# A change to a kernel

A Trainium2 kernel in raw Bass. Each change is traced through the code before it is run; then its result is given, and at the end why.

## The inputs

From the reference program:

~~~python
kernel_name = 'mk_gnn_preln_d2_gnn_r16_5bac3f'
~~~

The reference program's inputs, by name, type and shape:

~~~text
x: float32 [3125, 64]
src: int32 [103125]
dst: int32 [103125]
edge_attr_64: float32 [103125, 64]
node_vec1: float32 [3125, 1]
node_vec1_n2: float32 [3125, 1]
L0_gnn_W1l: float32 [64, 320]
L0_gnn_b1l: float32 [320]
L0_gnn_W1r: float32 [64, 320]
L0_gnn_b1r: float32 [320]
L0_gnn_att1: float32 [5, 64]
L0_gnn_bias1: float32 [64]
L0_gnn_W2l: float32 [64, 320]
L0_gnn_b2l: float32 [320]
L0_gnn_W2r: float32 [64, 320]
L0_gnn_b2r: float32 [320]
L0_gnn_att2: float32 [5, 64]
L0_gnn_bias2: float32 [64]
L0_gnn_Wfc: float32 [64, 64]
L0_gnn_bfc: float32 [64]
L1_gnn_ps_w: float32 [1, 64]
~~~

## The kernel

This version passes the check below. Parts that the changes do not touch are left out, as marked.

~~~python
from contextlib import ExitStack
import numpy as np
import concourse.bass as bass
from concourse import mybir
P = 128
N = 3125
E = 103125
F = 64
H = 5
HF = H * F
WN = 25
W = N // WN
# ... lines 13 to 18 stand in the diff
ROWP = ROW + 1
ZQ = [P, P, ZC - 2 * P]
# ... lines 21 to 23 left out
U = 4
S = 6
# ... lines 26 to 33 left out
KX = 3 * WN
KO = KX + 1
BIG = 1.0e30
# ... lines 37 to 42 left out
AX = mybir.AxisListType
# ... lines 44 to 52 left out
def shape_constants():
# ... lines 54 to 56 left out
    def put(name, value):
        c, w = at[name]
        a[:, c:c + w] = value
    head = np.arange(HW)[None, :] // WN
    node = np.arange(HW)[None, :] % WN
    put("ident", p == np.arange(P)[None, :])
    put("before", p < np.arange(P)[None, :])
# ... lines 64 to 73 stand in the diff
    return a
def build_program(nc, x, src, dst, edge_attr, node_vec1, node_vec1_n2,
# ... lines 76 to 81 left out
    def sb(name, shape, dt=F32):
        return ctx.enter_context(nc.sbuf_tensor(name, shape, dt))
    def sem(name):
        return ctx.enter_context(nc.semaphore(name))
    def dram(name, shape, dt=F32):
        return nc.dram_tensor(name, shape, dt).ap()
    with ctx:
        gat_rows = [dram(f"gat_rows{l}", [N, ROWP]) for l in range(2)]
        dst_rows = [dram(f"dst_rows{l}", [W + 1, KX, ZC], BF16) for l in range(2)]
# ... lines 91 to 98 left out
        def const(name, rows=P):
            c, w = at[name]
            return cst[0:rows, c:c + w]
# ... lines 102 to 107 stand in the diff
        att_mat = sb("att_mat", [P, 2, 3, HW])
        bias_tmp = sb("bias_tmp", [F + 1, HF])
        lin_tmp = sb("lin_tmp", [F + 1, HF])
        lin_sum = sb("lin_sum", [F + 1, H])
        bl_cols = sb("bl_cols", [F, 2, H])
        bias_col = sb("bias_col", [F, 2])
        out_bias = sb("out_bias", [F, 2])
# ... lines 115 to 117 left out
        early_b = sb("early_b", [P, S * U * ROWP])
# ... lines 119 to 146 left out
        xs = sb("xs", [CN, NC, F])
        xc_buf, xq_buf = sb("xc_buf", [P, NC * F]), sb("xq_buf", [P, NC * F])
        xc = xc_buf[0:CN, :].rearrange("p (c f) -> p c f", f=F)
        xq = xq_buf[0:CN, :].rearrange("p (c f) -> p c f", f=F)
        st = sb("st", [CN, 4, NC])
# ... lines 152 to 163 stand in the diff
        mean_T = sb("mean_T", [F, 5, HW])
        neg_max = sb("neg_max", [HW, W + 1])
        acc = acc_buf[0:HW, :].rearrange("p (w f) -> p w f", f=F + 1)
        acc2 = early_a[0:WN, :].rearrange("p (w f) -> p w f", f=F)
        resid = early_b[0:WN, 0:W * F].rearrange("p (w f) -> p w f", f=F)
# ... lines 169 to 185 left out
        scale = sb("scale", [HW, 2, U])
# ... lines 187 to 190 left out
        oh2 = sb("oh2", [P, U, WN])
        gate = sb("gate", [P, 2, U, WN])
        ps = ctx.enter_context(nc.psum_tensor("ps", [P, 8, 512], F32))
        loaded, phase = sem("loaded"), sem("phase")
        zeroed, weights_done = sem("zeroed"), sem("weights_done")
        counted, prefix_done, picked = sem("counted"), sem("prefix_done"), sem("picked")
        expanded, moved, expandedT, tab_ready, tab_stored = (
# ... lines 198 to 208 stand in the diff
                      "max_done1", "state_done0", "state_done1", "state_done2", "state_done3",
                      "nm_done0", "nm_done1", "p_half_done", "p_done", "scale_done", "p_turned", "p_e_done",
                      "sum_done", "acc_done0", "acc_done1", "acc_done2", "acc_done3"]
        es = {n: sem(n) for n in edge_names}
        gate_names = ["idx2_done", "prod_done", "pre_done", "pa_done", "oh2_done", "gate_done",
                      "sum2_done", "acc2_done0", "acc2_done1", "acc2_done2", "acc2_done3"]
        gs = {n: sem(n) for n in gate_names}
        gathered = [sem(f"gathered{u}") for u in range(S)]
        rel_loaded = [sem(f"rel_loaded{u}") for u in range(S)]
        dst_loaded = [sem(f"dst_loaded{u}") for u in range(S)]
        gathered2 = [sem(f"gathered2_{u}") for u in range(S)]
        ea_loaded = [sem(f"ea_loaded{u}") for u in range(S)]
        held_sp, held_pool, held_pe = sem("held_sp"), sem("held_pool"), sem("held_pe")
        final_done, feat_done, out_stored = sem("final_done"), sem("feat_done"), sem("out_stored")
        feat_stored, resid_loaded = sem("feat_stored"), sem("resid_loaded")
# ... lines 224 to 227 left out
        def hold(eng, semaphore, value):
            eng.wait_ge(semaphore, value)
            eng.sem_inc(held[eng], 1)
        def barrier(eng, n):
            eng.drain().then_inc(phase, 1)
            eng.wait_ge(phase, 5 * n)
        def logit_bank(u, hh):
            return (3, 4, 7)[(2 * u + hh) % 3]
        def window_regs(eng, engine_type, table, col, top):
            _, regs = nc.values_load_multi_w_load_instructions(
# ... lines 238 to 240 left out
        def edge_rounds(eng, layer, per_round, body):
            R = n_rounds(eng)
            with eng.Fori(0, R) as r:
                m_round = eng.snap((r + layer * R) * NIT + 1)
                per_round(r, eng.snap(m_round * S))
                def at_body(q):
                    m = eng.snap(m_round + q)
                    return q, eng.snap(m * S), m
                body(*at_body(0), True, False)
# ... lines 250 to 255 stand in the diff
            held[sp] = held_sp
            def load(dst_ap, src_ap):
                n_loads[0] += 16
                with nc.allow_non_contiguous_dma(reason="small weights and columns"):
                    sp.dma_start(dst_ap, src_ap).then_inc(loaded, 16)
# ... lines 261 to 290 left out
            for l in range(2):
                sp.dma_start(dst_rows[l][W], zero_rows[:, :]).then_inc(zero_stored, 16)
# ... lines 293 to 295 left out
            with sp.Fori(0, R) as r:
                hold(sp, tab_ready, r + 1)
                one = bass.ds(r, 1)
# ... lines 299 to 301 left out
                sp.dma_start(first_tab[one], first_o[:, :]).then_inc(tab_stored, 16)
                sp.dma_start(relT_tab[one].rearrange("a (g p) e -> (a p) g e", p=IP),
# ... lines 304 to 326 stand in the diff
                    ap = tab[one]
                    sp.dma_start(buf[:, :], ap.rearrange("a p i -> (a p) i") if len(ap.shape) == 3 else ap
                                 ).then_inc(tab_loaded[g], 16)
                hold(sp, tab_loaded[g], (r + 1) * (16 * len(bufs)))
            def edges(l):
                def per_round(r, k):
                    hold(sp, es["acc_done3"], k)
                    load_table(l, r, ((src_s, src_tab), (win_s, win_tab)))
                    cur[0] = r
                def body(q, k, m, is_first, is_last):
                    for u in range(S):
                        col = q * ITER + u * U
                        wins = window_regs(sp, mybir.EngineType.SP, win_s, col, W)
                        hold(sp, es["oh_done"], k + (u - S + 1))
                        sp.dma_start(rel_b[:, u, :],
                                     relT_tab[bass.ds(cur[0], 1), bass.ds(col, U), :].rearrange(
                                         "a i e -> (a i e)").partition_broadcast(KO)
                                     ).then_inc(rel_loaded[u], 16)
                        hold(sp, es["z_done2"], k + (u - S + 1))
                        for j in range(U):
                            sp.dma_start(dst_w[0:KX, u, j, :],
                                         dst_rows[l][bass.ds(wins[j], 1)].rearrange("a k z -> (a k) z")
                                         ).then_inc(dst_loaded[u], 16)
# ... lines 350 to 368 stand in the diff
            def body2(q, k, m, is_first, is_last):
                for u in range(S):
                    col = q * ITER + u * U
                    firsts = window_regs(sp, mybir.EngineType.SP, first_s, col, LAST)
                    hold(sp, gs["pre_done"], k + (u - S + 1))
                    for j in range(U):
                        sp.dma_start(ea[:, u, j, :], edge_attr[bass.ds(firsts[j], P), :]
# ... lines 376 to 378 left out
            sp.dma_start(out.rearrange("(w n) f -> n w f", n=WN), acc2[:, 0:W, :]).then_inc(out_stored, 16)
            sp.wait_ge(out_stored, 16)
        @block.gpsimd
        def _(pool):
            held[pool] = held_pool
            for s in list(es.values()) + list(gs.values()):
                pool.sem_inc(s, S)
            for ns in node_sem:
                for s in ns.values():
                    pool.sem_inc(s, 1)
            pool.wait_ge(counted, 2)
            barrier(pool, 1)
            def gathers(target, table, width, sems, done, used):
                def body(q, k, m, is_first, is_last):
                    for u in range(S):
                        pool.wait_ge(used, k + (u - S + 1))
                        hold(pool, done, k + (u + 1))
                        for j in range(U):
                            pool.indirect_dma_start(
                                out=target[:, u, j, :], out_offset=None, in_=table,
                                in_offset=bass.IndirectOffsetOnAxis(ap=idx[:, u, j:j + 1], axis=0)
# ... lines 400 to 411 stand in the diff
        def _(act):
            def root(n):
                act.wait_ge(var_done, n)
                act.activation(st[:, 2, :], st[:, 1, :], ACT.Sqrt).then_inc(sd_done, 1)
# ... lines 416 to 437 stand in the diff
                    act.copy(idx[:, u % S, :], src_s[:, bass.ds(table_col, U)]).then_inc(es["idx_done"], 1)
                def per_round(r, k):
                    act.wait_ge(tab_loaded[l], (r + 1) * 32)
                    for u in range(AHEAD):
                        make_idx(k, u, u * U)
                def exps(k, u, hh):
                    b = u % 2
                    act.wait_ge(es[f"nm_done{hh}"], k + (u + 1))
                    act.wait_ge(es["p_turned"], k + (u - 1))
                    for j in (2 * hh, 2 * hh + 1):
                        i = act.activation(p_T[:, b, j, :], ps[0:HW, logit_bank(u, hh), (j % 2) * P:(j % 2 + 1) * P], ACT.Exp,
                                           bias=nm[:, b, j:j + 1])
                    if hh == 0:
                        i.then_inc(es["p_half_done"], 1)
                    else:
                        i.then_inc(es["p_done"], 1)
                        act.wait_ge(es["acc_done3"], k + (u - 1))
                        act.activation(scale[:, b, :], dm[:, b, :], ACT.Exp).then_inc(es["scale_done"], 1)
                def copy_p(k, u):
                    act.wait_ge(es["p_turned"], k + (u + 1))
                    act.wait_ge(es["sum_done"], k + u)
                    act.copy(p_e[:, :, :].rearrange("p j k -> p (j k)"), ps[:, 5, 0:U * HW]
                             ).then_inc(es["p_e_done"], 1)
                def body(q, k, m, is_first, is_last):
                    for u in range(S + 2 if is_last else S):
                        b = u % 2
                        if u < S:
                            act.wait_ge(es["logit_done1"], k + (u - 1))
                            for z in range(2):
                                act.wait_ge(es[f"z_done{z}"], k + (u + 1))
                                act.activation(relu[:, b, z, :], ps[:, z, :], ACT.Relu
                                               ).then_inc(es[f"relu_done{z}"], 1)
                        if not (is_first and u < 2):
                            exps(k, u - 2, 1)
                            copy_p(k, u - 2)
                        if not (is_first and u < 1) and u <= S:
                            exps(k, u - 1, 0)
# ... lines 475 to 505 stand in the diff
            def per_round2(r, k):
# ... lines 507 to 509 left out
            def body2(q, k, m, is_first, is_last):
# ... lines 511 to 518 left out
        def _(pe):
            held[pe] = held_pe
            mm = pe.matmul
            ident = const("ident")
            def turn(o, i, rows_, start=True, stop=True):
                return mm(o, i, cst[0:rows_, at["ident"][0]:at["ident"][0] + rows_], start=start, stop=stop,
                          is_transpose=True)
# ... lines 526 to 528 left out
            mm(ps[:, 1, 0:1], const("ones"), cum[:, TC - 1:TC], start=True, stop=True).then_inc(prefix_done, 1)
            pe.wait_ge(counted, 2)
            R = n_rounds(pe)
            with pe.Fori(0, R) as r:
                for t in range(TC):
                    pe.wait_ge(picked, r * TC + (t + 1))
                    for a, lhs in enumerate((src_f[:, t, :], dst_f[:, t, 0:P], win_base[:, t, :],
                                             cst[:, at["tile_col"][0] + t:at["tile_col"][0] + t + 1])):
                        for hh in range(2):
                            m = mm(ps[0:P if a < 3 else 1, 2 * a + hh, 0:HALF], lhs,
# ... lines 539 to 541 left out
                for g in range(IG):
                    for t in range(TC):
                        m = mm(ps[0:IP, g // 3, (g % 3) * (P + 1):(g % 3 + 1) * (P + 1)],
# ... lines 545 to 577 stand in the diff
                    pe.wait_ge(dst_loaded[u], m_ * (16 * U))
# ... lines 579 to 616 left out
                def body(q, k, m, is_first, is_last):
                    for u in range(S + 2 if is_last else S):
                        lag1 = not (is_first and u < 1) and u <= S
                        lag2 = not (is_first and u < 2)
                        if u < S:
                            z_step(k, m, u)
                        if lag1:
                            logits(k, u - 1, 0)
                        if lag2:
                            turn_p(k, u - 2)
                        if lag1:
                            logits(k, u - 1, 1)
# ... lines 629 to 663 stand in the diff
                    pe.wait_ge(gathered2[u], m * (16 * U))
                    pe.wait_ge(gs["gate_done"], k + (u + 1))
                    pe.wait_ge(gs["acc2_done3"], k + (u - 1))
                    for j in range(U):
                        i = mm(ps[0:WN, b, j * F:(j + 1) * F], gate[:, b, j, :], feat_g[:, u, j, :],
# ... lines 669 to 672 left out
        def _(dve):
            TT, TS, STT, CP = dve.tensor_tensor, dve.tensor_scalar, dve.scalar_tensor_tensor, dve.tensor_copy
            def settle():
                dve.drain()
            dve.memset(src_i[:, TC - 1, :], 0)
            dve.memset(dst_i[:, TC - 1, :], -1)
# ... lines 679 to 686 stand in the diff
            dve.wait_ge(loaded, n_loads[0])
            CP(dst_f[:, :, 0:P], dst_i[:, :, :])
            CP(src_f[:, :, :], src_i[:, :, :])
            settle()
            TS(dst_y[:, :, :], dst_f[:, :, 0:P], 0.0, 1.0e6, ALU.is_lt, ALU.mult)
            dve.tensor_reduce(ext[:, 1, :], dst_f[:, :, 0:P], AX.X, ALU.max)
# ... lines 693 to 793 left out
            for l in range(2):
                TT(att_mat[:, l, 2, :], att_mat[:, l, 2, :], const("linsel"), ALU.add)
                STT(out_bias[:, l:l + 1], out_bias[:, l:l + 1], 1.0 / H, bias_col[:, l:l + 1], ALU.mult, ALU.add)
                for w_ext in (wl_ext, wr_ext):
                    TT(lin_tmp[:, :], w_ext[:, l, 0:HF], att_row[0:F + 1, l, :], ALU.mult)
                    settle()
                    dve.tensor_reduce(lin_sum[:, :], lin_tmp[:, :].rearrange("p (h f) -> p h f", h=H), AX.X, ALU.add)
                    settle()
# ... lines 802 to 810 stand in the diff
                TS(st[:, 0, :], st[:, 0, :], 1.0 / F, None, ALU.mult)
                settle()
                TT(xc[:, :, :], xs[:, :, :], st[:, 0, :].unsqueeze(2).to_broadcast([CN, NC, F]), ALU.subtract)
                settle()
                TT(xq[:, :, :], xc[:, :, :], xc[:, :, :], ALU.mult)
                settle()
                dve.tensor_reduce(st[:, 0, :], xq[:, :, :], AX.X, ALU.add)
                settle()
                TS(st[:, 1, :], st[:, 0, :], 1.0 / F, EPS, ALU.mult, ALU.add).then_inc(var_done, 1)
# ... lines 820 to 860 stand in the diff
                    dve.wait_ge(es["logit_done1"], k + (u - 2))
                    TS(oh[:, u % 3, :], rel_b[:, u % S, :], const("slot", KO), None, ALU.is_equal
                       ).then_inc(es["oh_done"], 1)
                def relu_last(k, u):
# ... lines 865 to 867 left out
                    TS(relu[0:n, u % 2, 2, :], ps[0:n, 2, :], 0.0, None, ALU.max).then_inc(es["relu_done2"], 1)
                def maxima(k, u, hh, wins):
# ... lines 870 to 877 left out
                    for j in (2 * hh, 2 * hh + 1):
# ... lines 879 to 885 left out
                        TT(state, m, state, ALU.min).then_inc(es[f"state_done{j}"], 1)
                def take_sums(k, u, wins):
                    dve.wait_ge(es["sum_done"], k + (u + 1))
                    dve.wait_ge(es["scale_done"], k + (u + 1))
                    for j in range(U):
                        a = acc[:, bass.ds(wins[j], 1), :].rearrange("p a f -> p (a f)")
                        dve.wait_ge(es[f"acc_done{(j - 1) % U}"], k + (u if j == 0 else u + 1))
                        STT(a, a, scale[:, u % 2, j:j + 1], ps[0:HW, 6, j * (F + 1):(j + 1) * (F + 1)],
                            ALU.mult, ALU.add).then_inc(es[f"acc_done{j}"], 1)
                def per_round(r, k):
                    dve.wait_ge(tab_loaded[l], (r + 1) * 32)
                def body(q, k, m, is_first, is_last):
                    col = q * ITER
                    if is_first:
                        one_hot(k, m, 0)
                        one_hot(k, m, 1)
                    wins = {}
                    for u in range(S + 2 if is_last else S):
                        lag1 = not (is_first and u < 1) and u <= S
                        lag2 = not (is_first and u < 2)
                        for v in (u - 2, u - 1):
                            if v not in wins and (not is_first or v >= 0) and v < S:
                                wins[v] = window_regs(dve, mybir.EngineType.DVE, win_s, col + v * U, W)
                        if u < S:
                            relu_last(k, u)
                        if lag1:
                            maxima(k, u - 1, 0, wins[u - 1])
                            maxima(k, u - 1, 1, wins[u - 1])
                        if lag2:
                            take_sums(k, u - 2, wins[u - 2])
                        if not (is_last and u + 2 >= S):
# ... lines 917 to 946 stand in the diff
            TT(xq[:, :, :], xc[:, :, :], st[:, 3, :].unsqueeze(2).to_broadcast([CN, NC, F]), ALU.mult)
            settle()
            TS(xq[:, :, :], xq[:, :, :], 0.0, None, ALU.max)
# ... lines 950 to 956 stand in the diff
                e = ea[:, u % S, :, :]
                TT(e, e, ps_row[:, :].unsqueeze(1).to_broadcast([P, U, F]), ALU.mult).then_inc(gs["prod_done"], 1)
                dve.wait_ge(gs["prod_done"], k + (u + 1))
                dve.tensor_reduce(pre[:, u % 2, :], e, AX.X, ALU.add).then_inc(gs["pre_done"], 1)
            def gates(k, u, col):
                TT(oh2[:, :, :], rel_s[:, bass.ds(col, U)].unsqueeze(2).to_broadcast([P, U, WN]),
# ... lines 963 to 967 left out
                TT(gate[:, u % 2, :, :], oh2[:, :, :], pa[:, u % 2, :].unsqueeze(2).to_broadcast([P, U, WN]),
                   ALU.mult).then_inc(gs["gate_done"], 1)
            def take_sums2(k, u, col):
                wins = window_regs(dve, mybir.EngineType.DVE, win_s, col, W)
                dve.wait_ge(gs["sum2_done"], k + (u + 1))
                for j in range(U):
                    a = acc2[:, bass.ds(wins[j], 1), :].rearrange("p a f -> p (a f)")
                    dve.wait_ge(gs[f"acc2_done{(j - 1) % U}"], k + (u if j == 0 else u + 1))
                    TT(a, a, ps[0:WN, u % 2, j * F:(j + 1) * F], ALU.add).then_inc(gs[f"acc2_done{j}"], 1)
# ... lines 977 to 994 left out
            TT(acc2[:, 0:W, :], acc2[:, 0:W, :], resid[:, :, :], ALU.add).then_inc(final_done, 1)
# ... lines 996 to 1012 left out
~~~

## The check

Each version is built for the chip and then run in the instruction-level simulator with its race detector on. The run must end, and the outputs must be finite and agree with the reference within bounds. A version can fail by a data race, a semaphore race, a deadlock, NaN or inf, wrong values, a read of memory that it has not written, or a refusal by the build. The simulator fills memory that was never written with NaN and refuses most reads of bytes that still belong to an earlier tile.

## Change 1, to the kernel above

~~~diff
--- before.py
+++ after.py
@@ -13,6 +13,7 @@
 HW = H * WN
 CN = 5 * WN
 NC = N // CN
+UC = 5
 LIN = 2 * H
 ZC = HF + LIN
 ROW = ZC + F + 1
@@ -64,10 +65,10 @@
     put("ones", 1.0)
     put("headmask", np.concatenate([(q * P + p) // F == head for q in range(3)], axis=1))
     put("linsel", 1.0 * (p - F == head) - 1.0 * (p - F - H == head))
-    put("outside", np.where((p < WN) & (p != node) | (p == KX), -BIG, 0.0))
+    put("outside", np.where((p % 3 == 0) & (p < KX) & (p // 3 != node) | (p == KX), -BIG, 0.0))
     put("nodesel", (p % WN == np.arange(WN)[None, :]) & (p < CN))
     put("winsel", p // WN == np.arange(5)[None, :])
-    put("slot", np.where(p < KX, p % WN, np.where(p == KX, WN, -7)))
+    put("slot", np.where(p <= KX, p // 3, -7))
     put("item_col", p + IP * np.arange(IG)[None, :])
     put("tile_col", p + P * np.arange(TC)[None, :])
     put("item_row", np.arange(ITEMS)[None, :])
@@ -102,6 +103,7 @@
         outside = sb("outside", [P, HW], BF16)
         wl_ext = sb("wl_ext", [F + 1, 2, ROW])
         wr_ext = sb("wr_ext", [F + 1, 2, ZC])
+        wlr_ext = sb("wlr_ext", [F + 1, 2, ZC])
         wfc_ext = sb("wfc_ext", [F + 1, F])
         att_row = sb("att_row", [P, 2, HF])
         att_col = sb("att_col", [P, 2, 3])
@@ -152,12 +154,13 @@
         cj = sb("cj", [CN, NC])
         ci = sb("ci", [WN, W])
         h_node = sb("h_node", [CN, F])
-        h_T = sb("h_T", [F + 1, CN])
-        row_o = sb("row_o", [CN, ROWP])
-        parts = sb("parts", [CN, 3, ZC], BF16)
+        h_T = sb("h_T", [F + 1, UC, CN])
+        row_o = early_b[0:CN, 0:UC * ROWP].rearrange("p (u k) -> p u k", u=UC)
+        parts = early_b[0:CN, UC * ROWP:UC * ROWP + UC * 3 * ZC // 2].bitcast(BF16).rearrange(
+            "p (u s z) -> p u s z", u=UC, s=3)
         rest = sb("rest", [CN, ZC])
         z_loop = sb("z_loop", [CN, HF])
-        s_loop = sb("s_loop", [CN, 3, H])
+        s_loop = sb("s_loop", [CN, 2, H])
         d_loop = sb("d_loop", [CN, H, WN])
         inv_l = sb("inv_l", [HW, 5])
         mean_x = sb("mean_x", [HW, 5, F])
@@ -198,11 +201,13 @@
             sem("expanded"), sem("moved"), sem("expandedT"), sem("tab_ready"), sem("tab_stored"))
         var_done, sd_done = sem("var_done"), sem("sd_done")
         zero_stored = sem("zero_stored")
-        node_names = ["h_node_done", "h_turned", "h_T_done", "proj_done", "row_done", "parts_done",
-                      "loop_spread", "loop_turned", "loop_done", "stored",
-                      "mean_done", "mean_turned", "mean_T_done", "mixed", "fc_done", "resid_done"]
-        node_sem = [{n: sem(f"{n}{g}") for n in node_names} for g in range(3)]
-        node_dma = [sem(f"node_dma{l}") for l in range(2)]
+        project_names = ["h_T_done", "proj_done", "row_done", "hi_done", "rest_done", "mid_done",
+                         "parts_done", "loop_spread", "loop_turned", "loop_done"]
+        mean_names = ["mean_done", "mean_turned", "mean_T_done", "mixed"]
+        node_names = [["h_node_done", "h_turned"] + project_names, mean_names + project_names,
+                      mean_names + ["h_T_done", "fc_done", "resid_done"]]
+        node_sem = [{n: sem(f"{n}{g}") for n in node_names[g]} for g in range(3)]
+        node_dma = [[sem(f"node_dma{l}_{u}") for u in range(UC)] for l in range(2)]
         acc_init, tab_loaded = sem("acc_init"), [sem(f"tab_loaded{g}") for g in range(3)]
         edge_names = ["idx_done", "oh_done", "z_done0", "z_done1", "z_done2", "relu_done0",
                       "relu_done1", "relu_done2", "logit_done0", "logit_done1", "max_done0",
@@ -250,6 +255,11 @@
                 with eng.Fori(1, NIT - 1) as q:
                     body(*at_body(q), False, False)
                 body(*at_body(NIT - 1), False, True)
+        def chunk_bodies(eng, body):
+            body(0, 0, True, False)
+            with eng.Fori(1, NC // UC - 1) as i:
+                body(i, eng.snap(i * UC), False, False)
+            body(NC // UC - 1, NC - UC, False, True)
         block = ctx.enter_context(nc.Block())
         @block.sync
         def _(sp):
@@ -304,23 +314,30 @@
                              relT_o[:, :, :]).then_inc(tab_stored, 16)
                 hold(sp, tab_stored, (r + 1) * 80)
             barrier(sp, 1)
-            def store_projections(l, c):
+            def store_projections(l):
                 ns = node_sem[l]
-                hold(sp, ns["row_done"], c + 2)
-                sp.dma_start(gat_rows[l][bass.ds(c * CN, CN), :], row_o[:, :]).then_inc(node_dma[l], 16)
-                hold(sp, ns["parts_done"], c + 2)
-                for v in range(5):
-                    sp.dma_start(
-                        dst_rows[l][bass.ds(c * 5 + v, 1)].rearrange("a (s n) z -> (a n) s z", n=WN),
-                        parts[v * WN:(v + 1) * WN, :, :]).then_inc(node_dma[l], 16)
-                hold(sp, node_dma[l], (c + 1) * 96)
-                sp.sem_inc(ns["stored"], 1)
-            def start_state(l):
-                for h in range(H):
-                    sp.dma_start(acc[h * WN:(h + 1) * WN, 0:W, :],
-                                 gat_rows[l].rearrange("(w n) k -> n w k", n=WN)[:, :, ZC:ROW]
-                                 ).then_inc(acc_init, 16)
-                sp.wait_ge(acc_init, 16 * H * (l + 1))
+                def start_state(i, c, u):
+                    hold(sp, node_dma[l][u], (i + 1) * 32)
+                    src_ap = gat_rows[l][bass.ds((c + u) * CN, CN), ZC:ROW].rearrange("(w n) k -> n w k", n=WN)
+                    for h in range(H):
+                        sp.dma_start(acc[h * WN:(h + 1) * WN, bass.ds((c + u) * 5, 5), :], src_ap
+                                     ).then_inc(acc_init, 16)
+                def body(i, c, is_first, is_last):
+                    for u in range(UC):
+                        rows_at = bass.ds((c + u) * CN, CN)
+                        hold(sp, ns["row_done"], c + (u + 2))
+                        sp.dma_start(gat_rows[l][rows_at, :], row_o[:, u, :]).then_inc(node_dma[l][u], 16)
+                        hold(sp, ns["parts_done"], c + (u + 2))
+                        sp.dma_start(dst_rows[l].rearrange("w (n s) z -> (w n) s z", s=3)[rows_at],
+                                     parts[:, u, :, :]).then_inc(node_dma[l][u], 16)
+                        if u >= 1:
+                            start_state(i, c, u - 1)
+                        elif not is_first:
+                            start_state(i - 1, c - UC, UC - 1)
+                    if is_last:
+                        start_state(i, c, UC - 1)
+                chunk_bodies(sp, body)
+                sp.wait_ge(acc_init, 16 * H * NC * (l + 1))
             def load_table(g, r, bufs):
                 one = bass.ds(r, 1)
                 for buf, tab in bufs:
@@ -350,19 +367,16 @@
                 cur = [0]
                 edge_rounds(sp, l, per_round, body)
             for l in range(2):
-                with sp.Fori(0, NC) as c:
-                    store_projections(l, c)
-                barrier(sp, 2 + 3 * l)
-                start_state(l)
-                barrier(sp, 3 + 3 * l)
+                store_projections(l)
+                barrier(sp, 2 + 2 * l)
                 edges(l)
-                barrier(sp, 4 + 3 * l)
+                barrier(sp, 3 + 2 * l)
             sp.wait_ge(feat_done, 1)
             sp.dma_start(feat_rows.rearrange("(c p) f -> p c f", p=CN), xq[:, :, :]).then_inc(feat_stored, 16)
             sp.dma_start(resid_rows.rearrange("(c p) f -> p c f", p=CN), xs[:, :, :]).then_inc(feat_stored, 16)
             sp.wait_ge(feat_stored, 32)
             sp.dma_start(resid[:, :, :], resid_rows.rearrange("(w n) f -> n w f", n=WN)).then_inc(resid_loaded, 16)
-            barrier(sp, 8)
+            barrier(sp, 6)
             def per_round2(r, k):
                 hold(sp, gs["acc2_done3"], k)
                 load_table(2, r, ((src_s, src_tab), (rel_s, rel_tab), (win_s, win_tab), (first_s, first_tab)))
@@ -400,12 +414,11 @@
                             ).then_inc(sems[u], 16)
                 return body
             for l in range(2):
-                barrier(pool, 2 + 3 * l)
-                barrier(pool, 3 + 3 * l)
+                barrier(pool, 2 + 2 * l)
                 edge_rounds(pool, l, lambda r, k: None,
                             gathers(rows, gat_rows[l][:, :], ROWP, gathered, es["idx_done"], es["sum_done"]))
-                barrier(pool, 4 + 3 * l)
-            barrier(pool, 8)
+                barrier(pool, 3 + 2 * l)
+            barrier(pool, 6)
             edge_rounds(pool, 0, lambda r, k: None,
                         gathers(feat_g, feat_rows[:, :], F, gathered2, gs["idx2_done"], gs["sum2_done"]))
         @block.scalar
@@ -416,22 +429,43 @@
             act.wait_ge(counted, 2)
             barrier(act, 1)
             root(1)
-            def project(l, c):
-                ns = node_sem[l]
-                act.wait_ge(ns["proj_done"], c + 2)
-                act.wait_ge(ns["stored"], c + 1)
-                act.wait_ge(ns["loop_done"], c + 1)
-                act.activation(row_o[:, 0:ROW], ps[0:CN, 0, 0:ROW], ACT.Copy).then_inc(ns["row_done"], 1)
-            def turn_mean(ns, c):
-                act.wait_ge(ns["mean_turned"], c + 2)
-                act.wait_ge(ns["mixed"], c + 1)
-                act.activation(mean_T[:, 0:4, :].rearrange("p v k -> p (v k)"), ps[0:F, 4, 0:4 * HW], ACT.Copy)
-                act.activation(mean_T[:, 4, :], ps[0:F, 5, 0:HW], ACT.Copy).then_inc(ns["mean_T_done"], 1)
-            def mix(ns, l, c, used):
-                act.wait_ge(ns["mixed"], c + 2)
-                act.wait_ge(used, c + 1)
-                act.activation(h_T[0:F, :], ps[0:F, 6, 0:CN], ACT.Relu, bias=out_bias[:, l:l + 1],
-                               scale=1.0 / H).then_inc(ns["h_T_done"], 1)
+            def node_stage(g):
+                ns = node_sem[g]
+                def turn_h(c, u):
+                    act.wait_ge(ns["h_turned"], c + (u + 2))
+                    act.activation(h_T[0:F, u % UC, :], ps[0:F, 6, 0:CN], ACT.Copy).then_inc(ns["h_T_done"], 1)
+                def turn_mean(c, u):
+                    act.wait_ge(ns["mean_turned"], c + (u + 2))
+                    act.wait_ge(ns["mixed"], c + (u + 1))
+                    act.activation(mean_T[:, 0:4, :].rearrange("p v k -> p (v k)"), ps[0:F, 4, 0:4 * HW], ACT.Copy)
+                    act.activation(mean_T[:, 4, :], ps[0:F, 5, 0:HW], ACT.Copy).then_inc(ns["mean_T_done"], 1)
+                def finish_layer(c, u):
+                    act.wait_ge(ns["mixed"], c + (u + 2))
+                    act.activation(h_T[0:F, u % UC, :], ps[0:F, 6, 0:CN], ACT.Relu, bias=out_bias[:, g - 1:g],
+                                   scale=1.0 / H).then_inc(ns["h_T_done"], 1)
+                def projections(i, c, u):
+                    if not (isinstance(i, int) and i == 0):
+                        act.wait_ge(node_dma[g][u], i * 32)
+                    act.wait_ge(ns["proj_done"], c + (u + 2))
+                    act.activation(parts[:, u, 0, :], ps[0:CN, 1, 0:ZC], ACT.Copy).then_inc(ns["hi_done"], 1)
+                    act.activation(row_o[:, u, 0:ROW], ps[0:CN, 0, 0:ROW], ACT.Copy).then_inc(ns["row_done"], 1)
+                    act.wait_ge(ns["rest_done"], c + (u + 2))
+                    act.activation(parts[:, u, 1, :], rest[:, :], ACT.Copy).then_inc(ns["mid_done"], 1)
+                def body(i, c, is_first, is_last):
+                    for u in range(UC):
+                        more = not (is_last and u == UC - 1)
+                        if g > 0 and more:
+                            turn_mean(c, u + 1)
+                        if g < 2:
+                            projections(i, c, u)
+                        if more:
+                            (finish_layer if g > 0 else turn_h)(c, u + 1)
+                if g > 0:
+                    turn_mean(0, 0)
+                    finish_layer(0, 0)
+                else:
+                    turn_h(0, 0)
+                chunk_bodies(act, body)
             def edges(l):
                 def make_idx(k, u, table_col):
                     act.wait_ge(es["sum_done"], k + (u - S + 1))
@@ -475,31 +509,14 @@
                         if not (is_last and u + AHEAD >= S):
                             make_idx(k, u + AHEAD, q * ITER + (u + AHEAD) * U)
                 edge_rounds(act, l, per_round, body)
-            ns = node_sem[0]
-            with act.Fori(0, NC) as c:
-                act.wait_ge(ns["h_turned"], c + 2)
-                act.wait_ge(ns["proj_done"], c + 1)
-                act.activation(h_T[0:F, :], ps[0:F, 2, 0:CN], ACT.Copy).then_inc(ns["h_T_done"], 1)
-                project(0, c)
-            barrier(act, 2)
-            barrier(act, 3)
-            edges(0)
-            barrier(act, 4)
-            ns = node_sem[1]
-            with act.Fori(0, NC) as c:
-                turn_mean(ns, c)
-                mix(ns, 0, c, ns["proj_done"])
-                project(1, c)
-            barrier(act, 5)
+            for l in range(2):
+                node_stage(l)
+                barrier(act, 2 + 2 * l)
+                edges(l)
+                barrier(act, 3 + 2 * l)
+            node_stage(2)
+            root(2)
             barrier(act, 6)
-            edges(1)
-            barrier(act, 7)
-            ns = node_sem[2]
-            with act.Fori(0, NC) as c:
-                turn_mean(ns, c)
-                mix(ns, 1, c, ns["fc_done"])
-            root(2)
-            barrier(act, 8)
             def make_idx2(k, u, table_col):
                 act.wait_ge(gs["sum2_done"], k + (u - S + 1))
                 act.copy(idx[:, u % S, :], src_s[:, bass.ds(table_col, U)]).then_inc(gs["idx2_done"], 1)
@@ -545,33 +562,64 @@
                                pick[:, t, g * IP:(g + 1) * IP], dst_f[:, t, :], start=(t == 0), stop=(t == TC - 1))
                 m.then_inc(expandedT, 1)
             barrier(pe, 1)
-            def project(l, c):
-                ns = node_sem[l]
-                pe.wait_ge(ns["h_T_done"], c + 2)
-                pe.wait_ge(ns["row_done"], c + 1)
-                pe.wait_ge(ns["loop_spread"], c + 1)
-                mm(ps[0:CN, 0, 0:ROW], h_T[:, :], wl_ext[:, l, :], start=True, stop=True)
-                mm(ps[0:CN, 1, 0:ZC], h_T[:, :], wr_ext[:, l, :], start=True, stop=True
-                   ).then_inc(ns["proj_done"], 1)
-            def spread_loops(l, c):
-                ns = node_sem[l]
-                pe.wait_ge(ns["loop_spread"], c + 2)
-                pe.wait_ge(ns["loop_done"], c + 1)
-                mm(ps[0:HW, 3, 0:5], d_loop[:, :, :].rearrange("p h n -> p (h n)"), const("winsel", CN),
-                   start=True, stop=True).then_inc(ns["loop_turned"], 1)
-            def turn_mean(ns, c):
-                pe.wait_ge(ns["mean_done"], c + 2)
-                hold(pe, ns["mean_T_done"], c + 1)
-                for v in range(5):
-                    m = turn(ps[0:F, 4 + v // 4, (v % 4) * HW:(v % 4 + 1) * HW], mean_x[:, v, :], HW)
-                m.then_inc(ns["mean_turned"], 1)
-            def mix(ns, l, c):
-                pe.wait_ge(ns["mean_T_done"], c + 2)
-                hold(pe, ns["h_T_done"], c + 1)
-                for h in range(H):
-                    m = mm(ps[0:F, 6, 0:CN], wl_ext[0:F, l, h * F:(h + 1) * F],
-                           mean_T[:, :, h * WN:(h + 1) * WN], start=(h == 0), stop=(h == H - 1))
-                m.then_inc(ns["mixed"], 1)
+            def node_stage(g):
+                ns = node_sem[g]
+                def turn_h(c, u):
+                    pe.wait_ge(ns["h_node_done"], c + (u + 2))
+                    hold(pe, ns["h_T_done"], c + (u + 1))
+                    turn(ps[0:F, 6, 0:CN], h_node[:, :], CN).then_inc(ns["h_turned"], 1)
+                def turn_mean(c, u):
+                    pe.wait_ge(ns["mean_done"], c + (u + 2))
+                    hold(pe, ns["mean_T_done"], c + (u + 1))
+                    for v in range(5):
+                        m = turn(ps[0:F, 4 + v // 4, (v % 4) * HW:(v % 4 + 1) * HW], mean_x[:, v, :], HW)
+                    m.then_inc(ns["mean_turned"], 1)
+                def mix(c, u):
+                    pe.wait_ge(ns["mean_T_done"], c + (u + 2))
+                    hold(pe, ns["h_T_done"], c + (u + 1))
+                    for h in range(H):
+                        m = mm(ps[0:F, 6, 0:CN], wl_ext[0:F, g - 1, h * F:(h + 1) * F],
+                               mean_T[:, :, h * WN:(h + 1) * WN], start=(h == 0), stop=(h == H - 1))
+                    m.then_inc(ns["mixed"], 1)
+                def project(c, u):
+                    pe.wait_ge(ns["h_T_done"], c + (u + 2))
+                    pe.wait_ge(ns["row_done"], c + (u + 1))
+                    pe.wait_ge(ns["loop_spread"], c + (u + 1))
+                    mm(ps[0:CN, 1, 0:ZC], h_T[:, u, :], wr_ext[:, g, :], start=True, stop=True)
+                    mm(ps[0:CN, 0, 0:ROW], h_T[:, u, :], wl_ext[:, g, :], start=True, stop=True)
+                    mm(ps[0:CN, 2, 0:ZC], h_T[:, u, :], wlr_ext[:, g, :], start=True, stop=True
+                       ).then_inc(ns["proj_done"], 1)
+                def spread_loops(c, u):
+                    pe.wait_ge(ns["loop_spread"], c + (u + 2))
+                    pe.wait_ge(ns["loop_done"], c + (u + 1))
+                    mm(ps[0:HW, 3, 0:5], d_loop[:, :, :].rearrange("p h n -> p (h n)"), const("winsel", CN),
+                       start=True, stop=True).then_inc(ns["loop_turned"], 1)
+                def final_linear(c, u):
+                    pe.wait_ge(ns["h_T_done"], c + (u + 2))
+                    pe.wait_ge(ns["resid_done"], c + (u + 1))
+                    mm(ps[0:CN, 7, 0:F], h_T[:, u, :], wfc_ext[:, :], start=True, stop=True
+                       ).then_inc(ns["fc_done"], 1)
+                def body(i, c, is_first, is_last):
+                    for u in range(UC):
+                        more = not (is_last and u == UC - 1)
+                        if more:
+                            (turn_mean if g > 0 else turn_h)(c, u + 1)
+                        if g == 2:
+                            final_linear(c, u)
+                        else:
+                            project(c, u)
+                            if not (is_first and u == 0):
+                                spread_loops(c, u - 1)
+                        if g > 0 and more:
+                            mix(c, u + 1)
+                    if g < 2 and is_last:
+                        spread_loops(c, UC - 1)
+                if g > 0:
+                    turn_mean(0, 0)
+                    mix(0, 0)
+                else:
+                    turn_h(0, 0)
+                chunk_bodies(pe, body)
             def edges(l):
                 def z_step(k, m_, u):
                     pe.wait_ge(gathered[u], m_ * (16 * U))
@@ -629,35 +677,13 @@
                         if lag2:
                             sums(k, u - 2)
                 edge_rounds(pe, l, lambda r, k: None, body)
-            ns = node_sem[0]
-            with pe.Fori(0, NC) as c:
-                pe.wait_ge(ns["h_node_done"], c + 2)
-                hold(pe, ns["h_T_done"], c + 1)
-                turn(ps[0:F, 2, 0:CN], h_node[:, :], CN).then_inc(ns["h_turned"], 1)
-                project(0, c)
-                spread_loops(0, c)
-            barrier(pe, 2)
-            barrier(pe, 3)
-            edges(0)
-            barrier(pe, 4)
-            ns = node_sem[1]
-            with pe.Fori(0, NC) as c:
-                turn_mean(ns, c)
-                mix(ns, 0, c)
-                project(1, c)
-                spread_loops(1, c)
-            barrier(pe, 5)
+            for l in range(2):
+                node_stage(l)
+                barrier(pe, 2 + 2 * l)
+                edges(l)
+                barrier(pe, 3 + 2 * l)
+            node_stage(2)
             barrier(pe, 6)
-            edges(1)
-            barrier(pe, 7)
-            ns = node_sem[2]
-            with pe.Fori(0, NC) as c:
-                turn_mean(ns, c)
-                mix(ns, 1, c)
-                pe.wait_ge(ns["h_T_done"], c + 2)
-                pe.wait_ge(ns["resid_done"], c + 1)
-                mm(ps[0:CN, 7, 0:F], h_T[:, :], wfc_ext[:, :], start=True, stop=True).then_inc(ns["fc_done"], 1)
-            barrier(pe, 8)
             def body2(q, k, m, is_first, is_last):
                 for u in range(S):
                     b = u % 2
@@ -679,8 +705,7 @@
             dve.memset(zero_rows[:, :], 0.0)
             dve.memset(wl_ext[:, :, :], 0.0)
             dve.memset(att_col[:, :, :], 0.0)
-            dve.memset(h_T[:, :], 1.0)
-            dve.memset(row_o[:, :], 0.0)
+            dve.memset(h_T[:, :, :], 1.0)
             dve.memset(neg_max[:, :], 0.0)
             settle()
             dve.memset(cum[:, :], 1.0).then_inc(zeroed, 1)
@@ -802,9 +827,12 @@
                     TS(w_ext[:, l, HF:HF + H], lin_sum[:, :], 0.2, None, ALU.mult)
                     TS(w_ext[:, l, HF + H:ZC], lin_sum[:, :], -0.2, None, ALU.mult)
                     settle()
+            TT(wlr_ext[:, :, :], wl_ext[:, :, 0:ZC], wr_ext[:, :, :], ALU.add)
             barrier(dve, 1)
+            dve.memset(early_b[0:CN, 0:UC * ROWP], 0.0)
             dve.memset(dst_w[:, :, :, :], 0.0)
             dve.memset(acc[:, :, :], 1.0)
+            settle()
             def center(n):
                 dve.tensor_reduce(st[:, 0, :], xs[:, :, :], AX.X, ALU.add)
                 settle()
@@ -820,41 +848,59 @@
                 dve.wait_ge(sd_done, n)
                 dve.reciprocal(st[:, 3, :], st[:, 2, :])
                 settle()
-            def project(l, c):
-                ns = node_sem[l]
-                r_ps = ps[0:CN, 1, :]
-                dve.wait_ge(ns["proj_done"], c + 2)
-                dve.wait_ge(ns["stored"], c + 1)
-                CP(parts[:, 0, :], r_ps[:, 0:ZC])
-                settle()
-                TT(rest[:, :], r_ps[:, 0:ZC], parts[:, 0, :], ALU.subtract)
-                settle()
-                CP(parts[:, 1, :], rest[:, :])
-                settle()
-                TT(parts[:, 2, :], rest[:, :], parts[:, 1, :], ALU.subtract).then_inc(ns["parts_done"], 1)
-                dve.wait_ge(ns["row_done"], c + 2)
-                TT(z_loop[:, :], row_o[:, 0:HF], r_ps[:, 0:HF], ALU.add)
-                TT(s_loop[:, 0, :], row_o[:, HF:HF + H], r_ps[:, HF:HF + H], ALU.add)
-                settle()
-                STT(z_loop[:, :], z_loop[:, :], 0.0, att_row[0:CN, l, :], ALU.max, ALU.mult)
-                settle()
-                dve.tensor_reduce(s_loop[:, 1, :], z_loop[:, :].rearrange("p (h f) -> p h f", h=H), AX.X, ALU.add)
-                settle()
-                STT(s_loop[:, 2, :], s_loop[:, 1, :], 0.8, s_loop[:, 0, :], ALU.mult, ALU.add)
-                settle()
-                dve.wait_ge(ns["loop_turned"], c + 1)
-                TT(d_loop[:, :, :], s_loop[:, 2, :].unsqueeze(2).to_broadcast([CN, H, WN]),
-                   const("nodesel", CN).unsqueeze(1).to_broadcast([CN, H, WN]), ALU.mult
-                   ).then_inc(ns["loop_spread"], 1)
-                dve.wait_ge(ns["loop_turned"], c + 2)
-                TS(neg_max[:, bass.ds(c * 5, 5)], ps[0:HW, 3, 0:5], -1.0, None, ALU.mult
-                   ).then_inc(ns["loop_done"], 1)
-            def mean(ns, c):
-                dve.reciprocal(inv_l[:, :], acc[:, bass.ds(c * 5, 5), F])
-                settle()
-                dve.wait_ge(ns["mean_turned"], c + 1)
-                TT(mean_x[:, :, :], acc[:, bass.ds(c * 5, 5), 0:F],
-                   inv_l[:, :].unsqueeze(2).to_broadcast([HW, 5, F]), ALU.mult).then_inc(ns["mean_done"], 1)
+            def node_stage(g):
+                ns = node_sem[g]
+                def h_of(c, u):
+                    dve.wait_ge(ns["h_turned"], c + (u + 1))
+                    TS(h_node[:, :], xc[:, bass.ds(c + u, 1), :].rearrange("p a f -> p (a f)"),
+                       st[:, 3, bass.ds(c + u, 1)], 0.0, ALU.mult, ALU.max).then_inc(ns["h_node_done"], 1)
+                def mean(c, u):
+                    a = acc[:, bass.ds((c + u) * 5, 5), :]
+                    dve.reciprocal(inv_l[:, :], a[:, :, F])
+                    settle()
+                    dve.wait_ge(ns["mean_turned"], c + (u + 1))
+                    TT(mean_x[:, :, :], a[:, :, 0:F],
+                       inv_l[:, :].unsqueeze(2).to_broadcast([HW, 5, F]), ALU.mult).then_inc(ns["mean_done"], 1)
+                def take_loops(c, u):
+                    dve.wait_ge(ns["loop_turned"], c + (u + 2))
+                    TS(neg_max[:, bass.ds((c + u) * 5, 5)], ps[0:HW, 3, 0:5], -1.0, None, ALU.mult
+                       ).then_inc(ns["loop_done"], 1)
+                def project(c, u, lag):
+                    dve.wait_ge(ns["proj_done"], c + (u + 2))
+                    z_ps = ps[0:CN, 2, :]
+                    STT(z_loop[:, :], z_ps[:, 0:HF], 0.0, att_row[0:CN, g, :], ALU.max, ALU.mult)
+                    dve.wait_ge(ns["hi_done"], c + (u + 2))
+                    TT(rest[:, :], ps[0:CN, 1, 0:ZC], parts[:, u, 0, :], ALU.subtract).then_inc(ns["rest_done"], 1)
+                    settle()
+                    dve.tensor_reduce(s_loop[:, 0, :], z_loop[:, :].rearrange("p (h f) -> p h f", h=H), AX.X, ALU.add)
+                    if lag:
+                        take_loops(c, u - 1)
+                    settle()
+                    STT(s_loop[:, 1, :], s_loop[:, 0, :], 0.8, z_ps[:, HF:HF + H], ALU.mult, ALU.add)
+                    dve.wait_ge(ns["mid_done"], c + (u + 2))
+                    TT(parts[:, u, 2, :], rest[:, :], parts[:, u, 1, :], ALU.subtract).then_inc(ns["parts_done"], 1)
+                    settle()
+                    dve.wait_ge(ns["loop_turned"], c + (u + 1))
+                    TT(d_loop[:, :, :], s_loop[:, 1, :].unsqueeze(2).to_broadcast([CN, H, WN]),
+                       const("nodesel", CN).unsqueeze(1).to_broadcast([CN, H, WN]), ALU.mult
+                       ).then_inc(ns["loop_spread"], 1)
+                def add_linear(c, u):
+                    dve.wait_ge(ns["fc_done"], c + (u + 2))
+                    xr = xs[:, bass.ds(c + u, 1), :].rearrange("p a f -> p (a f)")
+                    TT(xr, xr, ps[0:CN, 7, 0:F], ALU.add).then_inc(ns["resid_done"], 1)
+                def body(i, c, is_first, is_last):
+                    for u in range(UC):
+                        if not (is_last and u + 2 >= UC):
+                            (mean if g > 0 else h_of)(c, u + 2)
+                        if g == 2:
+                            add_linear(c, u)
+                        else:
+                            project(c, u, not (is_first and u == 0))
+                    if g < 2 and is_last:
+                        take_loops(c, UC - 1)
+                for u in range(2):
+                    (mean if g > 0 else h_of)(0, u)
+                chunk_bodies(dve, body)
             def edges(l):
                 def one_hot(k, m, u):
                     dve.wait_ge(rel_loaded[u % S], (m + u // S) * 16)
@@ -917,30 +963,12 @@
                             one_hot(k, m, u + 2)
                 edge_rounds(dve, l, per_round, body)
             center(1)
-            ns = node_sem[0]
-            with dve.Fori(0, NC) as c:
-                dve.wait_ge(ns["h_turned"], c + 1)
-                TS(h_node[:, :], xc[:, bass.ds(c, 1), :].rearrange("p a f -> p (a f)"),
-                   st[:, 3, bass.ds(c, 1)], 0.0, ALU.mult, ALU.max).then_inc(ns["h_node_done"], 1)
-                project(0, c)
-            barrier(dve, 2)
-            barrier(dve, 3)
-            edges(0)
-            barrier(dve, 4)
-            ns = node_sem[1]
-            with dve.Fori(0, NC) as c:
-                mean(ns, c)
-                project(1, c)
-            barrier(dve, 5)
-            barrier(dve, 6)
-            edges(1)
-            barrier(dve, 7)
-            ns = node_sem[2]
-            with dve.Fori(0, NC) as c:
-                mean(ns, c)
-                dve.wait_ge(ns["fc_done"], c + 2)
-                xr = xs[:, bass.ds(c, 1), :].rearrange("p a f -> p (a f)")
-                TT(xr, xr, ps[0:CN, 7, 0:F], ALU.add).then_inc(ns["resid_done"], 1)
+            for l in range(2):
+                node_stage(l)
+                barrier(dve, 2 + 2 * l)
+                edges(l)
+                barrier(dve, 3 + 2 * l)
+            node_stage(2)
             dve.memset(acc2[:, :, :], 0.0)
             settle()
             center(2)
@@ -950,7 +978,7 @@
             settle()
             TT(xq[:, :, :], xq[:, :, :], cj[:, :].unsqueeze(2).to_broadcast([CN, NC, F]), ALU.mult
                ).then_inc(feat_done, 1)
-            barrier(dve, 8)
+            barrier(dve, 6)
             def product(k, m, u):
                 dve.wait_ge(ea_loaded[u % S], (m + u // S) * (16 * U))
                 dve.wait_ge(gs["pa_done"], k + (u - 1))
~~~

### Trace

1. The diff in order.
   - Constants: `UC = 5`; `outside` and `slot` go from part-major to node-major rows.
   - Buffers: new `wlr_ext`. `h_T` gains 5 slots. `row_o` and `parts` become views of `early_b`. `s_loop` shrinks to 2.
   - Semaphores: per-stage name lists, and `node_dma[l][u]`.
   - `chunk_bodies`: a first body, `Fori(1, 4)`, a last body.
   - SP: `store_projections` also fills `acc` per chunk.
   - Barriers are renumbered 2..6 on every engine.
   - ACT, PE and DVE: `node_stage(g)` software-pipelines over banks 0-7.
   - DVE: `wlr_ext` sum, `early_b` memset, extra settle.

2. Sizes. HF=320, ZC=330, ROW=395, ROWP=396, NC=25. `early_b` holds 24·396=9504 floats. `row_o` takes 0..1979; `parts` takes 1980..4454, and 2475 floats are 4950 bf16 = 5·3·330. Both fit, disjoint. SBUF grows by 2640+2000 bytes and loses 1584+1980+20, a net of about 1 KiB, so no sum is needed.

3. Does the new row order agree on both sides? The store uses `"w (n s) z -> (w n) s z"`. Its w stride 75·330=24750 equals 25 times the n stride 990, so the merge holds. Node n, part s lands on row 3n+s. `dst_w[0:KX]` loads that row to partition 3n+s, and `slot` gives p // 3 = n there, and 75 // 3 = 25 = WN at p=KX, as before. `outside` puts -BIG only on p=3n with n != node, and on KX: one penalty per selected node. Values agree.

4. Who owns `early_b` when? Setup uses end at barrier 1. DVE then runs `dve.memset(early_b[0:CN, 0:UC * ROWP], 0.0)` and settles before any `h_node_done`. ACT's first write comes after `proj_done`, which descends from that semaphore. Pad column 395 is thus written before the DMA reads it. `parts` gets all three planes before `parts_done`: DVE waits `hi_done` and `mid_done`, so ACT's writes are covered. Before barrier `2 + 2 * l`, SP has waited `(i + 1) * 32` on every `node_dma[l][u]`, up to the last group's 160, so store reads of the views have ended before the edge stage. Layer 1 starts after barrier 3. The pad floats were in setup's memset; the edge stage's gathers fill `rows` at the same `ROWP` stride of `early_b`, so what they leave there is the pad column 395 of `gat_rows[0]`, which holds those floats. The view lines of the edge target are left out.

5. Slot reuse inside a stage. Group i=0 has no wait on ACT. For i=1, `act.wait_ge(node_dma[g][u], i * 32)` demands both DMAs of i=0 (2·16). For i=4 it is 128. The next DMAs on that semaphore need `row_done`, which ACT posts later, and SP's own `(i + 1) * 32` wait precedes its next issue on that u. No foreign increment can meet these waits. The Trainium skill says only the full count means landed; the full count is used.

6. `start_state` trips: u=1 handles slot 0, up to slot 3; slot 4 is handled at u=0 of the next group with `(i - 1, c - UC)`, waiting i·32; the last body adds slot 4, chunk 24. That is 25 chunks × 5 DMAs ×16 = 2000 = `16 * H * NC`; layer 1 ends at 4000. Does it overwrite `acc` before `mean` has read it? Chunk n's store follows `row_done`, back through project, h_T, mix, mean_T and turn to `mean_done` of n. Later means read other windows. Layer 0's memset of `acc` precedes the settle. Closed.

7. Layer 0 PE/ACT/DVE handshake, semaphores starting at 1. DVE: h_of(0), h_of(1) waits `h_turned` 2, posted by PE's prologue. Trip 0: PE turn(1) needs `h_node_done` 3 and `h_T_done` 2, both posted; project(0) follows; DVE h_of(2) needs turn(1). ACT writes hi and row, waits `rest_done`; DVE writes rest after `hi_done`. ACT posts mid; DVE posts parts and `loop_spread`. Trip 1: PE project(1) needs `loop_spread` 2, then spread_loops(0) posts `loop_turned` 2, which take_loops(0) awaits. A middle trip, n=12, repeats with 12 added. Last: turn(24) is issued at u=3; u=4 has no lookahead; PE's final spread feeds take_loops(24). No cycle.

8. Stages 1 and 2. PE turn_mean(n+1) needs `mean_done` n+3, supplied before DVE reaches mean(n+2); mix(n+1) needs ACT's mean_T(n+1), which ACT makes before projections(n). In stage 2, final_linear(n) needs `resid_done` n+1, from add_linear(n-1). These progress, and the name lists contain every key used.

9. PSUM sharing. project rewrites banks 0-2 after `row_done` and `loop_spread` of n-1; the latter comes after DVE's reads of banks 1 and 2. ACT's bank 1 read ends before `hi_done`, which gates DVE's bank 1 read; meanwhile ACT reads bank 0. Bank 3 is gated by `loop_done`, banks 4/5 by `mean_T_done`, 6 by `h_T_done`, 7 by `resid_done`. No overlap. Each DVE operation has only one PSUM tensor input; all PSUM writes are PE's.

10. `h_T` slots: chunk n+1 overwrites the slot of n-4. In stages 0 and 1 ACT has waited `proj_done` of n. In stage 2 the old `fc_done` wait is gone; does anything order final_linear(n-4)? `mixed` of n+1 comes from a matmul issued after it, and the Trainium skill states that matmuls complete in program order. Closed.

11. Numbers: `wlr_ext` is the column sum including the bias row, so bank 2 is row + r for z and for the linear column; 0.8·s + linear is unchanged. The sum follows a settle and precedes barrier 1. `rest`: rewritten after `mid_done` of n-1. z_loop, s_loop, d_loop: each DVE read-after-write has a settle, and d_loop waits `loop_turned` of n-1.

12. `inv_l`: mean(0)'s TT reads it and mean(1)'s `reciprocal` overwrites it with no wait between; the same gap recurs in stage 2. Is that a race? It is write-after-read on one engine. The Trainium skill calls the Vector queue strict FIFO, and says the next op starts only after the pipe empties; its stale-data warning concerns read-after-write, and each reciprocal is followed by `settle()` before its reader. An exception it gives for early starts concerns writes landing late, not reads happening late. It closes, with slight doubt about the detector.

13. Weighing: no certain fault is found. The riskiest new access is the per-chunk DMA into `acc` while means run, closed by `hold(sp, ns["row_done"], c + (u + 2))` and its chain; next is the `inv_l` overwrite, closed by in-order reads. The forecast is that the version ends cleanly with matching values.

Verdict before the run: it passes the check (chance of passing: 77 in 100).

### Result

The version failed with a data race.

~~~text
RaceCondition: Single-core race (core 0)
WRITE(inv_l) without proper synchronization with prior op READ(inv_l) which is DVE instruction #5013, but this WRITE is only synchronized with DVE instructions through #5012.
Prior Instruction I-12112 : DVE TensorTensor wait:S[mean_turned1]>=1 out=[dt.float32@mean_x_set:[[320, 125], [1, 320]]] in=[dt.float32@acc_buf_set:[[8190, 125], [65, 5], [1, 64]], dt.float32@inv_l_set:[[5, 125], [1, 5], [0, 64]]] op=AluOpType.mult  update:S[mean_done1]++1
Current Instruction I-12113 : DVE Reciprocal out=[dt.float32@inv_l_set:[[5, 125], [1, 5]]] in=[dt.float32@acc_buf_set+389:[[8190, 125], [65, 5]]] 
~~~

## Trying a fix

Step 12 names this gap but wrongly closes it: I-12113, the `reciprocal` of `mean(0, 1)`, overwrites `inv_l` while synchronized only through DVE #5012, whereas TensorTensor #5013 of `mean(0, 0)` reads it. A `settle()` opening `mean` covers the prologue, and stage 2 too.

~~~diff
--- before.py
+++ after.py
@@ -857,4 +857,5 @@
                 def mean(c, u):
                     a = acc[:, bass.ds((c + u) * 5, 5), :]
+                    settle()
                     dve.reciprocal(inv_l[:, :], a[:, :, F])
                     settle()
~~~

The drain completes the multiply of the previous chunk before `inv_l` is overwritten, on every path into `mean`. It waits for no other engine, so it adds no cycle, count or space. `h_node`, `z_loop`, `s_loop`, `rest` and `d_loop` already have a settle or a semaphore chain between reuses. What remains is a fault hidden behind this one in stage 1, stage 2 or layer 1, which had not finished when the run stopped. Chance of passing: 85 in 100.

The patched version passed the check.

The run confirms that a drain before `reciprocal` removes the reported race and that no second fault was hidden behind it; the patched version was not run on a chip. The patch cures the fault. In stage 2 it gives up any overlap of that write with `add_linear`; in stage 1's body `project` already settles before every mean but the first, which follows `mean(0, 1)` directly. Moving the `mean_turned` wait above `reciprocal` would also supply the order, but was not run.

## Why change 1 failed

The race detector's rule decides: a Vector write of bytes that the writing instruction does not itself read, as `reciprocal` writes `inv_l`, needs a drain or a completion wait after an earlier Vector read of the same bytes. Before the change, layer 1's `project(1, c)` supplied settles and the last stage waited for that chunk's `fc_done`.

Chip harm is unclear: the Trainium skill's Vector page says an op that is not held starts earlier, but measures stale read-after-write, not a write overtaking a read.

The trace in hindsight. Step 12 found the exact pair and its recurrence in stage 2, and then closed it, for what step 13 calls "in-order reads".

It took FIFO issue and the pipe drain as completion order. The Trainium skill calls that drain a start-to-start gap, not a data-visibility fence, and adds that an unheld next op starts earlier. The sentence that the early-start exception "concerns writes landing late, not reads happening late" has no support there.

The code itself gave the hint: `project` puts `settle()` between its reads of `s_loop` or `rest` and their next overwrite, while the `for u in range(2)` prologue puts nothing between the two means, and nothing stands between `mean(0, 1)` and the first body's `mean(0, 2)`, a pair that step 12 did not name for stage 1. In the last stage, `add_linear(n)` waits for a `fc_done` that follows `mean_done` of n+1, not of the n+2 just computed. Step 13 then ranked the place second, behind a DMA chain that holds.

To carry over. When a pipelining change calls a Vector helper twice in a row, look for a drain or a completion wait between one call's last read of a scratch buffer and the next call's first write to it. This checker does not accept queue order there.
